# Graph convolution with bias, residual add and layer normalisation in fp32

A Trainium2 kernel in raw Bass, and a series of changes to it. Each change is traced through the code, then its result is given.

The kernel streams `adj` in 16 blocks of 512 rows, each cut into 8 pieces that the sync and scalar queues load into the slots of `raw`, 32 partitions per quadrant. The vector engine transposes each piece into `trn` in two halves, and the tensor engine multiplies it with `h`, computed once from `x` and `w` in a prologue, summing into one of two `acc` banks. The scalar engine copies a finished bank to `sum_t`, and the tensor engine adds its two partition halves and turns it back to rows in `rows_ps` with `fold`. While the next block runs, the vector engine adds `x_rows` (the residual with the bias) into `y` and takes its statistics, and gpsimd normalises and stores the block. Named semaphores, with a `drain` between the two statistics steps on the vector engine, order this; blocks 0 and 1 are peeled and the other 14 run in a loop on each engine.

## The reference

~~~python
import numpy as np
import jax
import jax.numpy as jnp
def _softmax(x, axis=-1):
    return jax.nn.softmax(x, axis=axis)
def _gelu(x):
    return jax.nn.gelu(x, approximate=True)
def _silu(x):
    return jax.nn.silu(x)
def _sigmoid(x):
    return jax.nn.sigmoid(x)
def _layernorm(x, axis=-1, eps=1e-05):
    m = jnp.mean(x, axis=axis, keepdims=True)
    v = jnp.var(x, axis=axis, keepdims=True)
    return (x - m) / jnp.sqrt(v + eps)
def _scatter_add(tgt, idx, src, axis=0):
    return tgt.at[idx].add(src)
def _segment_sum(src, seg, n):
    return jax.ops.segment_sum(src, seg, n)
kernel_name = 'mk_adj_resnorm_d1_adj_r2_2981d6'
def setup_inputs(seed: int=0):
    np.random.seed(seed)
    _w = jnp.asarray
    def _rec_inputs():
        import jax
        import jax.numpy as jnp
        _gk = jax.random.key(seed)
        x = -0.000929 + 1 * jax.random.normal(jax.random.fold_in(_gk, 1), (8192, 64), jnp.float32)
        _w = (1.0 + jnp.arange(8192, dtype=jnp.float32)) ** (-0.5)
        _w = _w / _w.mean()
        _pij = jnp.clip(0.00195312 * _w[:, None] * _w[None, :], 0.0, 1.0)
        _a = jax.random.uniform(jax.random.fold_in(_gk, 2), (8192, 8192)) < _pij
        _a = jnp.logical_or(_a, jnp.eye(8192, dtype=bool))
        _af = _a.astype(jnp.float32)
        _af = _af * jax.random.uniform(jax.random.fold_in(_gk, 3), (8192, 8192), jnp.float32, 0.05, 1)
        adj = _af
        return (x, adj)
    x, adj = _rec_inputs()
    def _L0_gnn_setup():
        import jax, jax.numpy as jnp
        import numpy as np
        N = 8192
        F_IN = 64
        F_OUT = 64
        key = jax.random.key(seed)
        k1, k2, k3 = jax.random.split(key, 3)
        inp = jax.random.normal(k1, (N, F_IN), dtype=jnp.float32)
        adj = jax.random.uniform(k2, (N, N), dtype=jnp.float32)
        limit = np.sqrt(6.0 / (F_IN + F_OUT)).astype(np.float32)
        W = jax.random.uniform(k3, (F_IN, F_OUT), dtype=jnp.float32, minval=-limit, maxval=limit)
        b = jnp.zeros((F_OUT,), dtype=jnp.float32)
        return {'input': inp, 'adj': adj, 'W': W, 'b': b}
    _L0_gnn_all = _L0_gnn_setup()
    _L0_gnn_in = {k: v for k, v in _L0_gnn_all.items() if k in ('W', 'b')}
    del _L0_gnn_all
    return {'x': x, 'adj': adj, 'L0_gnn_W': _L0_gnn_in['W'], 'L0_gnn_b': _L0_gnn_in['b']}
def reference(x, adj, L0_gnn_W, L0_gnn_b):
    import jax
    import jax.numpy as jnp
    def _L0_gnn_ref(input, adj, W, b):
        import jax, jax.numpy as jnp
        import numpy as np
        N = 8192
        F_IN = 64
        F_OUT = 64
        h = input @ W
        out = adj @ h + b
        return out
    x = _layernorm(x + _L0_gnn_ref(x, adj, L0_gnn_W, L0_gnn_b), axis=-1)
    return x
_drawn_inputs = setup_inputs
def setup_inputs(seed=0):
    import zlib
    import numpy as np
    out = dict(_drawn_inputs(seed))
    spreads = {'L0_gnn_b': (0.0, 0.1)}
    factors = {}
    for name, (base, spread) in spreads.items():
        noise = np.random.default_rng([zlib.crc32(name.encode()), seed]).standard_normal(out[name].shape)
        drawn = base * np.exp(spread * noise) if base else spread * noise
        out[name] = jnp.asarray(drawn.astype(out[name].dtype))
    for name, factor in factors.items():
        out[name] = (out[name] * factor).astype(out[name].dtype)
    return out
~~~

## The kernel

This version passes the check below.

~~~python
import concourse.bass as bass
from concourse import mybir
from contextlib import ExitStack
def gnn_residual_layernorm(nc: bass.Bass, x: bass.AP, adj: bass.AP, w: bass.AP, bias: bass.AP, out: bass.AP):
    fp32 = mybir.dt.float32
    ALU = mybir.AluOpType
    ACT = mybir.ActivationFunctionType
    P = 128
    SQ = 32
    NQ = P // SQ
    N, F = x.shape
    QUAD = N // NQ
    CHUNKS = QUAD // SQ
    ROWS = 512
    BLOCKS = N // ROWS
    SUB = ROWS // SQ
    TILES = ROWS // P
    WIDTH = 256
    PIECES = QUAD // WIDTH
    CPP = WIDTH // SQ
    CPT = CPP // 2
    RAW = 4
    TRN = 4
    PAIRS = CHUNKS // 2
    GROUP = 4
    GROUPS = PAIRS // GROUP
    EPS = 1e-5
    assert PIECES % RAW == 0 and PIECES % TRN == 0 and CHUNKS * F * 4 == CPP * ROWS * 4
    ctx = ExitStack()
    with ctx:
        def sb(name, shape):
            return ctx.enter_context(nc.sbuf_tensor(name, shape, fp32))
        def pb(name, shape):
            return ctx.enter_context(nc.psum_tensor(name, shape, fp32))
        def sem(name):
            return ctx.enter_context(nc.semaphore(name))
        raw = sb("raw", [P, RAW, SUB, WIDTH])
        trn = sb("trn", [P, TRN, CPP, SUB, SQ])
        h = sb("h", [P, CHUNKS, F])
        x_chunks = trn[:, TRN - 1, :, :, :].rearrange("p c s q -> p (c s q)")
        x_rows = sb("x_rows", [P, BLOCKS, TILES * F])
        x_t = sb("x_t", [P, 2, GROUP * P])
        w2 = sb("w2", [P, F])
        bias_all = sb("bias_all", [P, TILES, F])
        ident = sb("ident", [P, P])
        fold = sb("fold", [P, F])
        sum_t = sb("sum_t", [P, 2, ROWS])
        y = sb("y", [P, TILES, F])
        centred = sb("centred", [P, TILES, F])
        normed = sb("normed", [P, 2, TILES, F])
        stats = sb("stats", [P, TILES, 6])
        moments = sb("moments", [P, TILES, 2])
        var_eps = sb("var_eps", [P, TILES])
        rstd = sb("rstd", [P, TILES])
        minus_half = sb("minus_half", [P, TILES])
        eps = sb("eps", [P, TILES])
        acc = [pb(f"acc{i}", [P, ROWS]) for i in range(2)]
        rows_ps = pb("rows_ps", [P, TILES, F])
        xt_ps = acc
        h_ps = [[pb(f"h_ps{g}{e}", [P, GROUP * F]) for e in range(2)] for g in range(2)]
        x_landed = sem("x_landed")
        w_landed = sem("w_landed")
        bias_landed = sem("bias_landed")
        rows_landed = sem("rows_landed")
        piece_landed = [sem(f"piece_landed{i}") for i in range(RAW)]
        consts_zeroed = sem("consts_zeroed")
        consts_ready = sem("consts_ready")
        bias_added = sem("bias_added")
        x_transposed = sem("x_transposed")
        x_t_ready = sem("x_t_ready")
        h_done = sem("h_done")
        h_ready = sem("h_ready")
        half_ready = sem("half_ready")
        piece_used = sem("piece_used")
        sum_ready = sem("sum_ready")
        rows_ready = sem("rows_ready")
        y_ready = sem("y_ready")
        moments_ready = sem("moments_ready")
        var_eps_ready = sem("var_eps_ready")
        rstd_ready = sem("rstd_ready")
        centred_ready = sem("centred_ready")
        normed_ready = sem("normed_ready")
        stored = [sem(f"stored{i}") for i in range(2)]
        adj_v = adj.rearrange("(b s q) (a k w) -> b a k q s w", s=SUB, q=SQ, a=NQ, k=PIECES)
        x_v = x.rearrange("(a c r) k -> a r c k", a=NQ, r=SQ)
        x_rows_v = x.rearrange("(b p t) k -> p b (t k)", b=BLOCKS, t=TILES)
        out_v = out.rearrange("(b p t) k -> b p t k", b=BLOCKS, t=TILES)
        block = ctx.enter_context(nc.Block())
        def over_blocks(engine, body):
            for parity in range(2):
                body(parity, parity, True)
            with nc.Fori(1, BLOCKS // 2, 1, engines=[engine]) as i:
                for parity in range(2):
                    body(i * 2 + parity, parity, False)
        def load_quadrants(eng, b, k, first, quadrants):
            if not (first and k < RAW):
                eng.wait_ge(half_ready, (b * PIECES + k - RAW + 1) * 2)
            for a in quadrants:
                eng.dma_start(raw[a * SQ:(a + 1) * SQ, k % RAW, :, :], adj_v[b, a, k]).then_inc(
                    piece_landed[k % RAW], 16)
        @block.sync
        def _(sp):
            for a in range(NQ):
                sp.dma_start(x_chunks[a * SQ:(a + 1) * SQ, :].rearrange("p (c k) -> p c k", k=F),
                             x_v[a]).then_inc(x_landed, 16)
            def body(b, parity, peeled):
                first = peeled and parity == 0
                for k in range(PIECES):
                    load_quadrants(sp, b, k, first, (0, 1))
            over_blocks(mybir.EngineType.SP, body)
        @block.scalar
        def _(act):
            def keep_h(g):
                act.wait_ge(h_done, g + 1)
                for e in range(2):
                    last = nc.scalar.copy(
                        h[:, :, :].rearrange("p (g n e) f -> p g e n f", e=2, n=GROUP)[:, g, e],
                        h_ps[g % 2][e][:, :].rearrange("p (n f) -> p n f", f=F))
                last.then_inc(h_ready, 1)
            act.dma_start(w2[0:F, :], w).then_inc(w_landed, 16)
            act.dma_start(w2[F:2 * F, :], w).then_inc(w_landed, 16)
            for k in range(RAW):
                load_quadrants(act, 0, k, True, (2, 3))
            for g in range(GROUPS):
                act.wait_ge(x_transposed, g + 1)
                if g >= 2:
                    act.wait_ge(h_done, g - 1)
                nc.scalar.copy(x_t[:, g % 2, :], xt_ps[g % 2][:, :]).then_inc(x_t_ready, 1)
                if g >= 1:
                    keep_h(g - 1)
            keep_h(GROUPS - 1)
            def body(b, parity, peeled):
                first = peeled and parity == 0
                for k in range(PIECES):
                    if not (first and k < RAW):
                        load_quadrants(act, b, k, first, (2, 3))
                    if k == 6 and not first:
                        evacuate(b - 1, 1 - parity)
            def evacuate(b, parity):
                act.wait_ge(piece_used, (b + 1) * PIECES)
                nc.scalar.copy(sum_t[:, parity, :], acc[parity][:, :]).then_inc(sum_ready, 1)
            over_blocks(mybir.EngineType.Activation, body)
            evacuate(BLOCKS - 1, 1)
        @block.tensor
        def _(pe):
            pe.wait_ge(consts_ready, 1)
            pe.wait_ge(x_landed, 16 * NQ)
            pe.wait_ge(w_landed, 32)
            def h_group(g):
                pe.wait_ge(x_t_ready, g + 1)
                if g >= 2:
                    pe.wait_ge(h_ready, g - 1)
                for n in range(GROUP):
                    for e in range(2):
                        last = nc.tensor.matmul(h_ps[g % 2][e][:, n * F:(n + 1) * F],
                                                x_t[e * F:(e + 1) * F, g % 2, n * P:(n + 1) * P],
                                                w2[e * F:(e + 1) * F, :], start=True, stop=True)
                last.then_inc(h_done, 1)
            for g in range(GROUPS):
                if g >= 2:
                    pe.wait_ge(x_t_ready, g - 1)
                for n in range(GROUP):
                    at = (g * GROUP + n) * 2 * F
                    last = nc.tensor.transpose(xt_ps[g % 2][:, n * P:(n + 1) * P],
                                               x_chunks[:, at:at + 2 * F], ident[:, :])
                last.then_inc(x_transposed, 1)
                if g >= 1:
                    h_group(g - 1)
            h_group(GROUPS - 1)
            def body(b, parity, peeled):
                first = peeled and parity == 0
                for k in range(PIECES):
                    if first:
                        pe.wait_ge(h_ready, GROUPS)
                    if k == 0 and not peeled:
                        pe.wait_ge(sum_ready, b - 1)
                    for half in range(2):
                        pe.wait_ge(half_ready, (b * PIECES + k) * 2 + half + 1)
                        for c in range(CPT):
                            cc = half * CPT + c
                            chunk = k * CPP + cc
                            e = chunk % 2
                            last = nc.tensor.matmul(
                                acc[parity][e * F:(e + 1) * F, :], h[:, chunk, :],
                                trn[:, k % TRN, cc, :, :].rearrange("p s q -> p (s q)"),
                                start=(chunk < 2), stop=(chunk >= CHUNKS - 2))
                    last.then_inc(piece_used, 1)
                    if k == 3 and not first:
                        to_rows(b - 1, 1 - parity, peeled)
            def to_rows(b, parity, zeroth):
                pe.wait_ge(sum_ready, b + 1)
                if not zeroth:
                    pe.wait_ge(y_ready, b)
                for t in range(TILES):
                    last = nc.tensor.matmul(rows_ps[:, t, :],
                                            sum_t[:, parity, :].rearrange("m (p t) -> m t p", t=TILES)[:, t, :],
                                            fold[:, :], start=True, stop=True)
                last.then_inc(rows_ready, 1)
            over_blocks(mybir.EngineType.PE, body)
            to_rows(BLOCKS - 1, 1, False)
        @block.vector
        def _(dve):
            def add_rows(b, zeroth):
                if not zeroth:
                    dve.wait_ge(centred_ready, b)
                dve.wait_ge(rows_ready, b + 1)
                nc.vector.tensor_tensor(y[:, :, :].rearrange("p t f -> p (t f)"),
                                        rows_ps[:, :, :].rearrange("p t f -> p (t f)"),
                                        x_rows[:, b, :], ALU.add).then_inc(y_ready, 1)
            def row_stats(b):
                dve.wait_ge(y_ready, b + 1)
                for t in range(TILES):
                    nc.vector.bn_stats(stats[:, t, :], y[:, t, :])
            def row_moments(b):
                dve.drain()
                for t in range(TILES):
                    last = nc.vector.bn_aggr(moments[:, t, :], stats[:, t, :])
                last.then_inc(moments_ready, 1)
            def body(b, parity, peeled):
                first = peeled and parity == 0
                for k in range(PIECES):
                    if first and k < RAW:
                        dve.wait_ge(piece_landed[k % RAW], 16 * NQ)
                    else:
                        dve.wait_ge(piece_landed[k % RAW], (b * (PIECES // RAW) + k // RAW + 1) * 16 * NQ)
                    if first and k == TRN - 1:
                        dve.wait_ge(x_transposed, GROUPS)
                    if not (first and k < TRN):
                        dve.wait_ge(piece_used, b * PIECES + k - TRN + 1)
                    for half in range(2):
                        c = half * CPT
                        nc.vector.transpose(
                            trn[:, k % TRN, c:c + CPT, :, :],
                            raw[:, k % RAW, :, c * SQ:(c + CPT) * SQ].rearrange("p s (c r) -> p c s r", r=SQ),
                        ).then_inc(half_ready, 1)
                    if not first:
                        if k == 4:
                            if peeled:
                                dve.wait_ge(bias_added, 1)
                            add_rows(b - 1, peeled)
                        elif k == 5:
                            row_stats(b - 1)
                        elif k == 6:
                            row_moments(b - 1)
            over_blocks(mybir.EngineType.DVE, body)
            add_rows(BLOCKS - 1, False)
            row_stats(BLOCKS - 1)
            row_moments(BLOCKS - 1)
        @block.gpsimd
        def _(pool):
            pool.memset(ident[:, :], 0.0).then_inc(consts_zeroed, 1)
            pool.memset(fold[:, :], 0.0).then_inc(consts_zeroed, 1)
            pool.memset(minus_half[:, :], -0.5).then_inc(consts_zeroed, 1)
            pool.memset(eps[:, :], EPS).then_inc(consts_zeroed, 1)
            pool.wait_ge(consts_zeroed, 4)
            pool.affine_select(out=ident[:, :], in_=ident[:, :], compare_op=ALU.not_equal, fill=1.0,
                               base=0, pattern=[[-1, P]], channel_multiplier=1).then_inc(consts_zeroed, 1)
            pool.affine_select(out=fold[:, :], in_=fold[:, :], compare_op=ALU.not_equal, fill=1.0,
                               base=0, pattern=[[-1, F]], channel_multiplier=1).then_inc(consts_zeroed, 1)
            pool.wait_ge(consts_zeroed, 6)
            pool.affine_select(out=fold[:, :], in_=fold[:, :], compare_op=ALU.not_equal, fill=1.0,
                               base=-F, pattern=[[-1, F]], channel_multiplier=1).then_inc(consts_ready, 1)
            pool.dma_start(bias_all[:, :, :], bias.rearrange("(a b f) -> a b f", a=1, b=1).to_broadcast([P, TILES, F])
                           ).then_inc(bias_landed, 16)
            pool.dma_start(x_rows[:, :, :], x_rows_v).then_inc(rows_landed, 16)
            pool.wait_ge(bias_landed, 16)
            pool.wait_ge(rows_landed, 16)
            for b in range(BLOCKS):
                last = pool.tensor_tensor(x_rows[:, b, :], x_rows[:, b, :],
                                          bias_all[:, :, :].rearrange("p t f -> p (t f)"), ALU.add)
            last.then_inc(bias_added, 1)
            def normalise(b, parity, first):
                pool.wait_ge(moments_ready, b + 1)
                pool.tensor_tensor(var_eps[:, :], moments[:, :, 1], eps[:, :],
                                   ALU.add).then_inc(var_eps_ready, 1)
                pool.wait_ge(var_eps_ready, b + 1)
                pool.tensor_tensor(rstd[:, :], var_eps[:, :], minus_half[:, :],
                                   ALU.pow).then_inc(rstd_ready, 1)
                pool.wait_ge(rstd_ready, b + 1)
                if not first:
                    pool.wait_ge(stored[parity], (b // 2) * 16)
                pool.tensor_tensor(centred[:, :, :], y[:, :, :],
                                   moments[:, :, 0:1].to_broadcast([P, TILES, F]),
                                   ALU.subtract).then_inc(centred_ready, 1)
                pool.wait_ge(centred_ready, b + 1)
                pool.tensor_tensor(normed[:, parity, :, :], centred[:, :, :],
                                   rstd[:, :].rearrange("p (t a) -> p t a", a=1).to_broadcast([P, TILES, F]),
                                   ALU.mult).then_inc(normed_ready, 1)
                pool.wait_ge(normed_ready, b + 1)
                pool.dma_start(out_v[b], normed[:, parity, :, :]).then_inc(stored[parity], 16)
            normalise(0, 0, True)
            normalise(1, 1, True)
            with nc.Fori(1, BLOCKS // 2, 1, engines=[mybir.EngineType.Pool]) as i:
                for parity in range(2):
                    normalise(i * 2 + parity, parity, False)
            for parity in range(2):
                pool.wait_ge(stored[parity], BLOCKS // 2 * 16)
_INS = ['x', 'adj', 'L0_gnn_W', 'L0_gnn_b']
_OUTS = [((8192, 64), 'float32')]
def kernel(**inputs):
    import numpy as _np
    import concourse.bacc as _bacc
    from concourse import mybir as _mybir
    from concourse.bass_utils import run_bass_kernel_spmd as _run
    nc = _bacc.Bacc("TRN2", target_bir_lowering=False, num_devices=1)
    arrays, args = {}, []
    for name in _INS:
        a = _np.ascontiguousarray(inputs[name])
        arrays[f"in_{name}_dram"] = a
        args.append(nc.dram_tensor(f"in_{name}_dram", a.shape, _mybir.dt.from_np(a.dtype), kind="ExternalInput").ap())
    for i, (shape, dtype) in enumerate(_OUTS):
        dt = _mybir.dt.from_np(_np.dtype(dtype))
        args.append(nc.dram_tensor(f"out_{i}_dram", shape, dt, kind="ExternalOutput").ap())
    gnn_residual_layernorm(nc, *args)
    r = _run(nc, [arrays], core_ids=[0])
    return r.results[0]["out_0_dram"]
~~~

## The check

Each version is built for the chip and then run in the instruction-level simulator with its race detector on. The run must end, and the outputs must be finite and agree with the reference within bounds. A version can fail by a data race (a PSUM bank conflict among them), a semaphore race, a deadlock, NaN or inf, wrong values, a read of memory that it has not written, or a refusal by the build. The simulator fills memory that was never written with NaN and refuses most reads of bytes that still belong to an earlier tile.

## Change 1, to the kernel above

~~~diff
--- before.py
+++ after.py
@@ -19,8 +19,8 @@
     PIECES = QUAD // WIDTH
     CPP = WIDTH // SQ
     CPT = CPP // 2
-    RAW = 4
-    TRN = 4
+    RAW = 2
+    TRN = 2
     PAIRS = CHUNKS // 2
     GROUP = 4
     GROUPS = PAIRS // GROUP
~~~

The change reduces the slots of `raw` and of `trn` from four each to two each. Two things are to be checked: whether `load_quadrants` for `k == 6` on the scalar queue gets its `half_ready` count before `add_rows` waits on `rows_ready`, and whether `x_chunks`, now in slot 1 of `trn`, is overwritten only after `x_transposed` reaches `GROUPS`.

With `RAW = 2`, piece 6 of block `b` is loaded once `half_ready` reaches `(b * PIECES + 6 - 2 + 1) * 2`, which is `(8b + 5) * 2`: both halves of pieces 0 to 4. `evacuate(b - 1, 1 - parity)` follows on that queue, then `to_rows` raises `rows_ready`. The vector queue holds all ten of those transposes ahead of `add_rows`. Piece 4 needs `piece_used` at `8b + 3`, from tensor pieces 0 to 2, issued before `to_rows` at `k == 3`, and its load precedes piece 6 on the scalar queue. No wait leads back to `add_rows`; the count is met exactly.

`x_chunks` is slot 1, and piece 0 writes slot 0. Before piece 1, `k == TRN - 1` holds, so the vector engine waits for `x_transposed` at 8, one increment per group of tensor transposes. Those groups depend on landings, constants and the prologue copies, none on piece 1. Later pieces wait on `piece_used`, two behind. Each slot's `piece_landed` gets 64 per piece, matching `b * (PIECES // RAW) + k // RAW + 1`, and the slot is reloaded only after both halves of its old piece.

Verdict: it passes the check.

Result: the version passed the check.

## Change 2, to the kernel above

~~~diff
--- before.py
+++ after.py
@@ -240,7 +240,7 @@
                             add_rows(b - 1, peeled)
                         elif k == 5:
                             row_stats(b - 1)
-                        elif k == 6:
+                        elif k == 2:
                             row_moments(b - 1)
             over_blocks(mybir.EngineType.DVE, body)
             add_rows(BLOCKS - 1, False)
~~~

The change moves the call `row_moments(b - 1)` in the vector body from piece 6 to piece 2, with `add_rows` and `row_stats` left at pieces 4 and 5. Two things are to be checked: whether `stats` holds block `b - 1` when `bn_aggr` reads it, and whether `y` holds block `b - 1` when `moments_ready` releases `normalise(b - 1)`.

`stats` has one writer, the `bn_stats` in `row_stats`, called at `k == 5` and once after the loop. In block 0 `first` is true, so the vector body makes none of the three calls. In block 1 it transposes pieces 0, 1 and 2 and then calls `row_moments(0)`. `dve.drain()` waits only for vector instructions already issued, and no `bn_stats` is among them. The first `bn_aggr(moments[:, t, :], stats[:, t, :])` therefore reads `stats` before any instruction has written it; `row_stats(0)` comes three pieces later. In each later block `b`, `stats` at piece 2 would hold block `b - 2`.

`y` is written by `add_rows(b - 1, peeled)` at piece 4. `moments_ready` rises on the last `bn_aggr`, at piece 2, and of the vector engine's counts `normalise(b - 1)` waits only on that one before it subtracts the mean from `y`. In block 1 gpsimd would be released to read `y` before `add_rows(0, True)`. This second fault comes after the first, because its signal is attached to the `bn_aggr` that already reads the empty `stats`.

Verdict: it reads memory that it has not written, or goes out of bounds.

Result: the version read memory that it had not written, or went out of bounds.

~~~text
RuntimeError: Attempt to read data for sbuf tensor stats (id: 19) accessed memory that's uninitialized
~~~

## Change 3, to the kernel above

~~~diff
--- before.py
+++ after.py
@@ -234,7 +234,7 @@
                             raw[:, k % RAW, :, c * SQ:(c + CPT) * SQ].rearrange("p s (c r) -> p c s r", r=SQ),
                         ).then_inc(half_ready, 1)
                     if not first:
-                        if k == 4:
+                        if k == 3:
                             if peeled:
                                 dve.wait_ge(bias_added, 1)
                             add_rows(b - 1, peeled)
~~~

The change moves `add_rows(b - 1, peeled)`, with its wait on `bias_added`, in the vector body from piece 4 to piece 3. Two things are to be checked: whether `y` is free of its readers in `normalise(b - 2)` when `add_rows` writes it, and whether `evacuate` and `to_rows` can raise `rows_ready` to `b` with no transpose beyond piece 3.

In block `b`, `add_rows(b - 1, peeled)` waits for `centred_ready` at `b - 1`, except for block 0, which has no predecessor in `y`. `normalise(b - 2)` raises that count with the instruction that reads `y`, so the old `y` has been consumed. The `bn_stats` readers of block `b - 2` finished earlier: `normalise(b - 2)` starts on `moments_ready`, which `row_moments` raises after `dve.drain()`. That call stands at piece 6 of block `b - 1`, ahead of this wait on the vector queue, so the count arrives.

The scalar load of piece 6 waits for `half_ready` at `(8b + 3) * 2`, pieces 0 to 2 of block `b`; `evacuate` then needs `piece_used` at `8b`, all of block `b - 1`. `to_rows` follows the tensor matmuls of piece 3, which need `half_ready` at `(8b + 4) * 2`. The vector queue holds those eight transposes ahead of `add_rows`, and piece 3 itself needs `piece_used` at `8b` and its landing, whose load waits for `half_ready` at `8b * 2`. `rows_ready` reaches `b` without piece 4, and `bias_added` comes from gpsimd's setup, which waits on no vector work.

Verdict: it passes the check.

Result: the version passed the check.
